# A change to a kernel

A Trainium2 kernel in raw Bass. Each change is traced through the code before it is run; then its result is given, and at the end why.

## The inputs

From the reference program:

~~~python
kernel_name = 'mk_flamingo_gated_d1_seqx_r4_05d586'
~~~

The reference program's inputs, by name, type and shape:

~~~text
x: float32 [16, 128, 256]
ctx_1024: float32 [16, 128, 256]
fside_BxS2_0: float32 [16, 128]
itok_BxS2_0_7: int32 [16, 128]
mask_BxS2_bf0: bool [16, 128]
g_xattn: float32 [1]
g_ffn: float32 [1]
L0_xattn_Wq: float32 [256, 256]
L0_xattn_Wk_b: float32 [8, 256, 256]
L0_xattn_Wv_b: float32 [8, 256, 256]
L0_xattn_Wo: float32 [256, 256]
L0_xattn_bo: float32 [256]
L0_ffn_w_router: float32 [256]
L0_ffn_W_qkv: float32 [768, 256]
L0_ffn_W_out: float32 [256, 256]
L0_ffn_g1: float32 [256]
L0_ffn_g2: float32 [256]
L0_ffn_W1: float32 [682, 256]
L0_ffn_W2: float32 [682, 256]
L0_ffn_W3: float32 [256, 682]
~~~

## The kernel

This version passes the check below. Parts that the changes do not touch are left out, as marked.

~~~python
import numpy as np
import concourse.bass as bass
from concourse import mybir
from contextlib import ExitStack
F32 = mybir.dt.float32
BF16 = mybir.dt.bfloat16
I32 = mybir.dt.int32
U32 = mybir.dt.uint32
U8 = mybir.dt.uint8
ALU = mybir.AluOpType
ACT = mybir.ActivationFunctionType
AX = mybir.AxisListType
P = 128
B = 16
D = 256
KC = D // P
H = 16
HD = D // H
G = 4
C = H // G
SLOT = P // G
E = 8
NTILE = B + E
DFF = 682
FC = 6
DFFP = FC * P
NEG = -float(2 ** 100)
SCALE = 1.0 / float(HD) ** 0.5
LN_EPS = 1e-5
RMS_EPS = 1e-6
NS = 2
NB = B // NS
UN = 4
def at_least(eng, sem, n):
    if not (isinstance(n, int) and n == 0):
        eng.wait_ge(sem, n)
def turns(eng, n, body):
    body(0)
    with eng.Fori(1, n) as i:
        body(i)
def build(nc, x, ctx_in, times, times_t, bucket_t, pad, pad_t, g_x, g_f, wq, wkv, wo, bo,
          w_router, wqkv_t, wout_t, g1, g2, w1t, w2t, w3t, out):
    stack = ExitStack()
    with stack:
        def sb(name, shape, dt=F32):
            return stack.enter_context(nc.sbuf_tensor(name, shape, dt))
        def pair(name, shape, dt=F32):
            return [sb(f"{name}{s}", shape, dt) for s in range(NS)]
        def sem(name):
            return stack.enter_context(nc.semaphore(name))
        def sems(name, n=NS):
            return [sem(f"{name}{s}") for s in range(n)]
        token_of_slot = nc.dram_tensor("token_of_slot", [NTILE * P, 1], F32, kind="Internal").ap()
        kv_sorted = nc.dram_tensor("kv_sorted", [NTILE * P, 2 * D], F32, kind="Internal").ap()
# ... lines 55 to 73 left out
        wo_pad = sb("wo_pad", [P, C, D])
        raw_qkv = sb("raw_qkv", [P, KC, 3 * D])
        wq2_pad = sb("wq2_pad", [P, KC, H * SLOT])
        wk2_pad = sb("wk2_pad", [P, KC, H * SLOT])
        wv2 = sb("wv2", [P, KC, D])
        wout_pad = sb("wout_pad", [P, C, D])
        raw_ff = sb("raw_ff", [P, 2, KC, DFF])
        w1_pad = sb("w1_pad", [P, KC, DFFP])
        w2_pad = sb("w2_pad", [P, KC, DFFP])
        w3_pad = sb("w3_pad", [P, FC, D])
        g1_col = sb("g1_col", [P, KC])
        g2_col = sb("g2_col", [P, KC])
        router_row = sb("router_row", [P, D])
        bias_row = sb("bias_row", [P, D])
# ... lines 88 to 148 left out
        x2 = pair("x2", [P, D])
        h2 = pair("h2", [P, D])
        h2_t = pair("h2_t", [P, KC, P])
        probs_flat = [t[:, :, :, :].rearrange("p g c m -> p (g c m)") for t in probs]
        tanh_a = [t[:, 0:DFFP] for t in probs_flat]
        silu_a = tanh_a
        hidden = [t[:, DFFP:2 * DFFP] for t in probs_flat]
        tile_kv = [probs_flat[0][:, j * 2 * D:(j + 1) * 2 * D] for j in range(UN)]
        tile_ctx = [probs_flat[1][:, j * D:(j + 1) * D] for j in range(UN)]
        tile_ctx_t = [probs_flat[1][:, (UN + j) * D:(UN + j + 1) * D].rearrange("p (k m) -> p k m", k=KC)
                      for j in range(2)]
        x3 = pair("x3", [P, D])
        y_out = pair("y_out", [P, D])
        banks = [stack.enter_context(nc.psum_tensor(f"bank{i}", [P, 512], F32)) for i in range(8)]
        def bank(s, g):
            return banks[4 * s + g]
        bucket_loaded = sem("bucket_loaded")
        small_loaded = sem("small_loaded")
        rows_loaded = sem("rows_loaded")
        weights_loaded = sem("weights_loaded")
        wkv_loaded = sem("wkv_loaded")
        pool_const = sem("pool_const")
# ... lines 171 to 216 left out
        scores_t_ready = sems("scores_t_ready")
        probs_ready = sems("probs_ready")
        pv_ready = sems("pv_ready")
        attn_t_ready = sems("attn_t_ready")
# ... lines 221 to 229 left out
        h2_t_ready = sems("h2_t_ready")
        ff_a_ready = sems("ff_a_ready")
        ff_b_ready = sems("ff_b_ready")
        tanh_ready = sems("tanh_ready")
        hidden_ready = sems("hidden_ready")
        ff_ready = sems("ff_ready")
        out_ready = sems("out_ready")
# ... lines 237 to 239 left out
        def _(sp):
            sp.dma_start(bucket_i[:, :], bucket_t).then_inc(bucket_loaded, 16)
            sp.dma_start(wkv_sb[:, :, :, :].rearrange("p a e n -> p (a e n)"), wkv).then_inc(wkv_loaded, 16)
            sp.wait_ge(table_filled, 16 * B)
            sp.dma_start(table_rows[:, :], token_of_slot.rearrange("(t m) o -> t (m o)", m=P)).then_inc(table_loaded, 16)
            def load_x(s, it):
                sp.dma_start(x_sb[s][:, :], x[bass.ds(NS * it + s, 1), :, :].rearrange("a p d -> (a p) d")
                             ).then_inc(x_loaded[s], 16)
            for s in range(NS):
                load_x(s, 0)
            def store_tiles(i):
                for j in range(UN):
                    sp.wait_ge(kv_copied[j], i + 1)
                    sp.dma_start(kv_sorted[bass.ds((UN * i + j) * P, P), :], tile_kv[j][:, :]).then_inc(kv_stored[j], 16)
            turns(sp, NTILE // UN, store_tiles)
            def half(it, s, has_x, has_z, more):
                if has_z:
                    sp.wait_ge(out_ready[s], it)
                    sp.dma_start(out[bass.ds(NS * (it - 1) + s, 1), :, :].rearrange("a p d -> (a p) d"), y_out[s][:, :]
                                 ).then_inc(out_stored[s], 16)
                if has_x and more:
                    sp.wait_ge(x_bias_ready[s], it + 1)
                    sp.wait_ge(xn_ready[s], it + 1)
                    load_x(s, it + 1)
            def rows(it, first=False, last=False, more=True):
                for s in range(NS):
                    half(it, s, not last, not first, more)
            rows(0, first=True)
            with sp.Fori(1, NB - 1) as it:
                rows(it)
            rows(NB - 1, more=False)
            rows(NB, last=True)
            for s in range(NS):
                sp.wait_ge(out_stored[s], 16 * NB)
            for j in range(UN):
                sp.wait_ge(kv_stored[j], 16 * (NTILE // UN))
        @block.gpsimd
        def _(pool):
# ... lines 278 to 315 left out
            for b in range(B):
                pool.indirect_dma_start(out=token_of_slot, out_offset=bass.IndirectOffsetOnAxis(ap=slot_u[:, b:b + 1], axis=0),
                                        in_=token_ids[:, b:b + 1], in_offset=None).then_inc(table_filled, 16)
            for s in range(NS):
                pool.memset(k_pad[s][:, :, :], 0.0)
# ... lines 321 to 330 left out
            def hold():
                pool.wait_ge(table_ready, 1)
            def carry(n):
                at_least(pool, pool_carried, n)
                pool.tensor_tensor(pool_held[:, :], neg_half[0:1, 0:1], neg_half[0:1, 0:1], ALU.add).then_inc(pool_carried, 1)
            def gather_tiles(i):
# ... lines 337 to 340 left out
                for j in range(UN):
                    pool.wait_ge(index_ready, i + 1)
                    at_least(pool, ctx_turned[j], i)
                    carry(UN * i + j)
                    pool.indirect_dma_start(out=tile_ctx[j][:, :], out_offset=None, in_=ctx_in,
                                            in_offset=bass.IndirectOffsetOnAxis(ap=tile_index[:, j:j + 1], axis=0)
                                            ).then_inc(ctx_gathered[j], 16)
            turns(pool, NTILE // UN, gather_tiles)
            def gather_kv(s, it):
                pool.tensor_copy(kv_index[s][:, :], slot_u[:, bass.ds(NS * it + s, 1)]).then_inc(kv_index_ready[s], 1)
                pool.wait_ge(kv_index_ready[s], it + 1)
                carry(NTILE + NS * it + s)
                pool.indirect_dma_start(out=kv_raw[s][:, :], out_offset=None, in_=kv_sorted,
                                        in_offset=bass.IndirectOffsetOnAxis(ap=kv_index[s][:, 0:1], axis=0)
                                        ).then_inc(kv_gathered[s], 16)
            def spread_kv(s, it):
                pool.tensor_copy(k_pad[s][:, :, 0:HD], kv_raw[s][:, 0:D].rearrange("p (h d) -> p h d", h=H)
                                 ).then_inc(k_pad_ready[s], 1)
                pool.tensor_copy(v1[s][:, :, 0:HD], kv_raw[s][:, D:2 * D].rearrange("p (h d) -> p h d", h=H)
                                 ).then_inc(v1_ready[s], 1)
            def add_bias(s, it):
                pool.wait_ge(x_loaded[s], 16 * it + 16)
                at_least(pool, x1_ready[s], it)
                pool.tensor_tensor(x_bias[s][:, :], x_sb[s][:, :], bias_row[:, :], ALU.add).then_inc(x_bias_ready[s], 1)
            def power(s, it, k):
                if k == 0:
                    at_least(pool, h2_ready[s], it)
                pool.wait_ge(pow_asked[s], 3 * it + k + 1)
                if k == 0:
                    pool.wait_ge(kv_gathered[s], 16 * it + 16)
                    at_least(pool, k_in_psum[s], 2 * it)
                    at_least(pool, pv_ready[s], 2 * it)
                pool.tensor_tensor(pow_out[s][:, :], pow_in[s][:, :], neg_half[:, :], ALU.pow).then_inc(pow_ready[s], 1)
            for j in range(UN):
# ... lines 375 to 377 left out
            pool.wait_ge(weights_ready, 1)
            def half(it, s, has_x, y_it, more):
                if has_x:
                    power(s, it, 0)
                    spread_kv(s, it)
                    add_bias(s, it)
                    if more:
                        hold()
                        pool.wait_ge(v1_ready[s], it + 1)
                        gather_kv(s, it + 1)
                if y_it is not None:
                    power(1 - s, y_it, 2)
                if has_x:
                    power(s, it, 1)
            def rows(it, first=False, last=False, more=True):
                half(it, 0, not last, None if first else it - 1, more)
                if not last:
                    half(it, 1, True, it, more)
            rows(0, first=True)
            with pool.Fori(1, NB - 1) as it:
                rows(it)
            rows(NB - 1, more=False)
            rows(NB, last=True)
        @block.scalar
        def _(act):
            act.dma_start(gates_raw[:, 0:1], g_x.rearrange("(a n) -> a n", a=1).to_broadcast([P, 1])).then_inc(small_loaded, 16)
            act.dma_start(gates_raw[:, 1:2], g_f.rearrange("(a n) -> a n", a=1).to_broadcast([P, 1])).then_inc(small_loaded, 16)
            act.dma_start(g1_col[:, :], g1).then_inc(small_loaded, 16)
            act.dma_start(g2_col[:, :], g2).then_inc(small_loaded, 16)
            act.dma_start(time_cols[:, :], times_t).then_inc(small_loaded, 16)
            act.dma_start(pad_cols[:, :], pad_t).then_inc(small_loaded, 16)
            act.dma_start(router_row[:, :], w_router.rearrange("(a n) -> a n", a=1).to_broadcast([P, D])).then_inc(small_loaded, 16)
            act.dma_start(bias_row[:, :], bo.rearrange("(a n) -> a n", a=1).to_broadcast([P, D])).then_inc(small_loaded, 16)
            act.dma_start(time_rows[:, :], times.rearrange("(a b) t -> a (b t)", a=1).to_broadcast([P, B * P])).then_inc(rows_loaded, 16)
            act.dma_start(pad_rows[:, :], pad.rearrange("(a b) t -> a (b t)", a=1).to_broadcast([P, B * P])).then_inc(rows_loaded, 16)
            act.dma_start(raw_q[:, :, :], wq.rearrange("(k p) n -> p k n", p=P)).then_inc(weights_loaded, 16)
            act.dma_start(raw_qkv[:, :, :], wqkv_t.rearrange("(k p) n -> p k n", p=P)).then_inc(weights_loaded, 16)
            act.dma_start(raw_ff[:, 0, :, :], w1t.rearrange("(k p) n -> p k n", p=P)).then_inc(weights_loaded, 16)
            act.dma_start(raw_ff[:, 1, :, :], w2t.rearrange("(k p) n -> p k n", p=P)).then_inc(weights_loaded, 16)
            act.dma_start(w3_pad[:, 0:FC - 1, :], w3t[0:(FC - 1) * P, :].rearrange("(k p) n -> p k n", p=P)).then_inc(weights_loaded, 16)
            act.wait_ge(dve_const, 1)
            for g in range(G):
                for dst, src in ((wo_pad, wo), (wout_pad, wout_t)):
                    act.dma_start(dst[SLOT * g:SLOT * g + HD, :, :],
                                  src.rearrange("(c g j) n -> g j c n", c=C, g=G)[g]).then_inc(weights_loaded, 16)
            act.dma_start(w3_pad[0:DFF - (FC - 1) * P, FC - 1, :], w3t[(FC - 1) * P:DFF, :]).then_inc(weights_loaded, 16)
            act.wait_ge(small_loaded, 16 * 8)
            act.activation(gates[:, :], gates_raw[:, :], ACT.Tanh).then_inc(gates_ready, 1)
            def copy_tiles(i):
                for j in range(UN):
                    act.wait_ge(ctx_turned[j], i + 1)
                    act.activation(tile_ctx_t[j % 2][:, :, :], banks[j % 2][:, 0:D].rearrange("p (k m) -> p k m", k=KC),
                                   ACT.Copy).then_inc(ctx_t_ready[j], 1)
            turns(act, NTILE // UN, copy_tiles)
            def three(t):
                return t.rearrange("p (k m) -> p k m", k=KC)
            def copy_xn(s, it):
                act.wait_ge(xn_in_psum[s], it + 1)
                act.activation(xn_t[s][:, :, :], three(bank(s, 0)[:, 0:D]), ACT.Copy).then_inc(xn_t_ready[s], 1)
            def copy_qk(s, u):
                act.wait_ge(q_in_psum[s], u + 1)
                act.activation(q_t[s][:, :, :], bank(s, 1)[:, :].rearrange("p (c m) -> p c m", c=C),
                               ACT.Copy).then_inc(q_t_ready[s], 1)
                act.wait_ge(k_in_psum[s], u + 1)
                act.activation(k_t[s][:, :, :], bank(s, 2)[:, :].rearrange("p (c m) -> p c m", c=C),
                               ACT.Identity, bias=minus_one_rows[:, 0:1]).then_inc(k_t_ready[s], 1)
            def copy_v(s, it):
                act.wait_ge(v_in_psum[s], it + 1)
                act.activation(v2[s][:, :, 0:HD], bank(s, 3)[:, 0:D].rearrange("p (h d) -> p h d", h=H),
                               ACT.Copy).then_inc(v2_ready[s], 1)
            def exponentials(s, u):
                act.wait_ge(scores_t_ready[s], u + 1)
                for g in range(G):
                    act.activation(probs[s][:, g, :, :], bank(s, g)[:, :].rearrange("p (c m) -> p c m", c=C),
                                   ACT.Exp, scale=SCALE).then_inc(probs_ready[s], 1)
            def copy_h(s, it):
                act.wait_ge(h_in_psum[s], it + 1)
                act.activation(h_t[s][:, :, :], three(bank(s, 3)[:, 0:D]), ACT.Copy).then_inc(h_t_ready[s], 1)
            def copy_h2(s, it):
                act.wait_ge(h2_in_psum[s], it + 1)
                act.activation(h2_t[s][:, :, :], three(bank(s, 0)[:, 0:D]), ACT.Copy).then_inc(h2_t_ready[s], 1)
            def tanh_half(s, it):
                act.wait_ge(ff_a_ready[s], it + 1)
                act.activation(tanh_a[s][:, 0:512], bank(s, 1)[:, :], ACT.Tanh, scale=0.5)
                act.activation(tanh_a[s][:, 512:DFFP], bank(s, 2)[:, 0:DFFP - 512], ACT.Tanh, scale=0.5
                               ).then_inc(tanh_ready[s], 1)
            def half(it, s, has_x, y_it):
                t = 1 - s
                if y_it is not None:
                    copy_h(t, y_it)
                    copy_qk(t, 2 * y_it + 1)
                    copy_v(t, y_it)
                if has_x:
                    copy_xn(s, it)
                    copy_qk(s, 2 * it)
                if y_it is not None:
                    exponentials(t, 2 * y_it + 1)
                if has_x:
                    exponentials(s, 2 * it)
                if y_it is not None:
                    copy_h2(t, y_it)
                    tanh_half(t, y_it)
            def rows(it, first=False, last=False):
                half(it, 0, not last, None if first else it - 1)
                if not last:
                    half(it, 1, True, it)
            rows(0, first=True)
            with act.Fori(1, NB) as it:
                rows(it)
            rows(NB, last=True)
        @block.tensor
        def _(pe):
            pe.wait_ge(consts_ready, 1)
            pe.wait_ge(onehot_ready, 1)
            pe.matmul(banks[6][:, 0:P], before_b[:, :], onehot_b[:, :, :], start=True, stop=True)
            pe.matmul(banks[7][:, 0:P], ones_b[:, :], onehot_b[:, :, :], start=True, stop=True).then_inc(counts_ready, 1)
            pe.wait_ge(table_loaded, 16)
            pe.transpose(banks[5][:, 0:NTILE], table_rows[:, :], ident[0:NTILE, 0:NTILE]).then_inc(table_turned, 1)
            def turn(dst, src):
                for k in range(KC):
                    ins = pe.transpose(dst[:, k * P:(k + 1) * P], src[:, k * P:(k + 1) * P], ident[:, :])
                return ins
            def turn_tile(j, i):
                pe.wait_ge(ctx_gathered[j], 16 * i + 16)
                turn(banks[j % 2], tile_ctx[j]).then_inc(ctx_turned[j], 1)
            def project_tile(j, i):
                expert = nc.tensor.value_load(expert_i[0:1, bass.ds(UN * i + j, 1)], min_val=0, max_val=E - 1)
                pe.wait_ge(ctx_t_ready[j], i + 1)
                at_least(pe, kv_copied[j], i)
                for k in range(KC):
                    ins = pe.matmul(banks[2 + j][:, :], tile_ctx_t[j % 2][:, k, :],
                                    wkv_sb[:, k, bass.ds(expert, 1), :].rearrange("p a n -> p (a n)"),
                                    start=(k == 0), stop=(k == KC - 1))
                ins.then_inc(kv_in_psum[j], 1)
# ... lines 512 to 514 left out
            def tiles(i):
                turn_tile(0, i)
                for j in range(UN):
                    if j + 1 < UN:
                        if j + 1 >= 2:
                            pe.wait_ge(ctx_t_ready[j - 1], i + 1)
                        turn_tile(j + 1, i)
                    project_tile(j, i)
            turns(pe, NTILE // UN, tiles)
            def turn_xn(s, it):
                pe.wait_ge(xn_ready[s], it + 1)
                turn(bank(s, 0), xn[s]).then_inc(xn_in_psum[s], 1)
            def project_pad(dst, w, act_t):
                for c in range(C):
                    for k in range(KC):
                        ins = pe.matmul(dst[:, c * P:(c + 1) * P], w[:, k, c * P:(c + 1) * P], act_t[:, k, :],
                                        start=(k == 0), stop=(k == KC - 1))
                return ins
            def q_and_k_layer1(s, it):
                pe.wait_ge(k_pad_ready[s], it + 1)
                for c in range(C):
                    ins = pe.transpose(bank(s, 2)[:, c * P:(c + 1) * P],
                                       k_pad[s][:, G * c:G * c + G, :].rearrange("p g w -> p (g w)"), ident[:, :])
                ins.then_inc(k_in_psum[s], 1)
                pe.wait_ge(xn_t_ready[s], it + 1)
                project_pad(bank(s, 1), wq_pad, xn_t[s]).then_inc(q_in_psum[s], 1)
            def head(t, c, g):
                return t[SLOT * g:SLOT * g + SLOT, c, :]
            def four(m):
                return m[:, :].unsqueeze(1).to_broadcast([P, C, P])
            def scores(s, u):
                pe.wait_ge(masks_ready[s], u + 1)
                pe.wait_ge(q_t_ready[s], u + 1)
                pe.wait_ge(k_t_ready[s], u + 1)
                for g in range(G):
                    pe.matmul(bank(s, g)[:, :].rearrange("p (c m) -> p c m", c=C), ident_b[:, :], four(neg_l[s]),
                              start=True, stop=False, skip_group_check=True)
                for c in range(C):
                    for g in range(G):
                        ins = pe.matmul(bank(s, g)[:, c * P:(c + 1) * P], head(q_t[s], c, g), head(k_t[s], c, g),
                                        start=False, stop=(c == C - 1), skip_group_check=True)
                ins.then_inc(scores_ready[s], 1)
            def turn_max(s, u):
                pe.wait_ge(max_ready[s], u + 1)
                for c in range(C):
                    ins = pe.transpose(bank(s, 0)[:, c * P:(c + 1) * P],
                                       max_pad[s][:, c, :, :].rearrange("p g w -> p (g w)"), ident[:, :])
                ins.then_inc(max_in_psum[s], 1)
            def scores_turned(s, u):
                for g in (1, 2, 3, 0):
                    if g == 0:
                        pe.wait_ge(q_aug_ready[s], u + 1)
                    pe.matmul(bank(s, g)[:, :].rearrange("p (c m) -> p c m", c=C), ident_b[:, :], four(neg_t[s]),
                              start=True, stop=False, skip_group_check=True)
                for c in range(C):
                    for g in range(G):
                        ins = pe.matmul(bank(s, g)[:, c * P:(c + 1) * P], head(k_t[s], c, g), head(q_aug[s], c, g),
                                        start=False, stop=(c == C - 1), skip_group_check=True)
                ins.then_inc(scores_t_ready[s], 1)
            def weigh_values(s, u, v):
                for g in range(G):
                    pe.wait_ge(probs_ready[s], G * u + g + 1)
                    for c in range(C):
                        ins = pe.matmul(bank(s, 0)[SLOT * g:SLOT * g + SLOT, c * P:(c + 1) * P], v[s][:, G * c + g, :],
                                        probs[s][:, g, c, :], start=True, stop=True)
                ins.then_inc(pv_ready[s], 1)
            def mix_heads(s, u, w):
                pe.wait_ge(attn_t_ready[s], u + 1)
                for c in range(C):
                    ins = pe.matmul(bank(s, 2)[:, 0:D], attn_t[s][:, c, :], w[:, c, :], start=(c == 0), stop=(c == C - 1))
                ins.then_inc(mixed_ready[s], 1)
            def turn_score(s, it):
                pe.wait_ge(score_ready[s], it + 1)
                pe.transpose(bank(s, 0)[:, 0:P], score_wide[s][:, :], ident[:, :]).then_inc(score_in_psum[s], 1)
            def turn_h(s, it):
                pe.wait_ge(h_ready[s], it + 1)
                turn(bank(s, 3), h[s]).then_inc(h_in_psum[s], 1)
            def qkv_layer2(s, it):
                pe.wait_ge(h_t_ready[s], it + 1)
                project_pad(bank(s, 1), wq2_pad, h_t[s]).then_inc(q_in_psum[s], 1)
                project_pad(bank(s, 2), wk2_pad, h_t[s]).then_inc(k_in_psum[s], 1)
                for k in range(KC):
                    ins = pe.matmul(bank(s, 3)[:, 0:D], h_t[s][:, k, :], wv2[:, k, :], start=(k == 0), stop=(k == KC - 1))
                ins.then_inc(v_in_psum[s], 1)
            def turn_h2(s, it):
                pe.wait_ge(h2_ready[s], it + 1)
                turn(bank(s, 0), h2[s]).then_inc(h2_in_psum[s], 1)
            def ff_place(s, n, first, second):
                return (bank(s, first)[:, n * P:(n + 1) * P] if n < 4 else bank(s, second)[:, (n - 4) * P:(n - 3) * P])
            def ff_up(s, it):
                pe.wait_ge(h2_t_ready[s], it + 1)
                for w, first, second, done in ((w1_pad, 1, 2, ff_a_ready), (w2_pad, 3, 0, ff_b_ready)):
                    for n in range(FC):
                        for k in range(KC):
                            ins = pe.matmul(ff_place(s, n, first, second), w[:, k, n * P:(n + 1) * P], h2_t[s][:, k, :],
                                            start=(k == 0), stop=(k == KC - 1))
                    ins.then_inc(done[s], 1)
            def ff_down(s, it):
                pe.wait_ge(hidden_ready[s], it + 1)
                for n in range(FC):
                    ins = pe.matmul(bank(s, 3)[:, 0:D], hidden[s][:, n * P:(n + 1) * P], w3_pad[:, n, :],
                                    start=(n == 0), stop=(n == FC - 1))
                ins.then_inc(ff_ready[s], 1)
            pe.wait_ge(weights_ready, 1)
            pe.wait_ge(consts_ready, 1 + 2 * NS)
            def half(it, s, has_x, y_it, has_z):
                t = 1 - s
                has_y = y_it is not None
                if has_y:
                    turn_h(t, y_it)
                    turn_score(t, y_it)
                    qkv_layer2(t, y_it)
                if has_z:
                    ff_down(s, it - 1)
                if has_x:
                    turn_xn(s, it)
                    q_and_k_layer1(s, it)
                if has_y:
                    pe.wait_ge(v2_ready[t], y_it + 1)
                    scores(t, 2 * y_it + 1)
                if has_x:
                    at_least(pe, out_ready[s], it)
                    scores(s, 2 * it)
                if has_y:
                    turn_max(t, 2 * y_it + 1)
                    scores_turned(t, 2 * y_it + 1)
                if has_x:
                    turn_max(s, 2 * it)
                    scores_turned(s, 2 * it)
                if has_y:
                    weigh_values(t, 2 * y_it + 1, v2)
                if has_x:
                    pe.wait_ge(v1_ready[s], it + 1)
                    weigh_values(s, 2 * it, v1)
                if has_y:
                    mix_heads(t, 2 * y_it + 1, wout_pad)
                if has_x:
                    mix_heads(s, 2 * it, wo_pad)
                if has_y:
                    turn_h2(t, y_it)
                    ff_up(t, y_it)
            def rows(it, first=False, last=False):
                half(it, 0, not last, None if first else it - 1, not first)
                if not last:
                    half(it, 1, True, it, not first)
            rows(0, first=True)
            with pe.Fori(1, NB) as it:
                rows(it)
            rows(NB, last=True)
            ff_down(1, NB - 1)
        @block.vector
        def _(dve):
            dve.memset(wo_pad[:, :, :], 0.0)
            dve.memset(wout_pad[:, :, :], 0.0)
            dve.memset(w3_pad[:, FC - 1, :], 0.0).then_inc(dve_const, 1)
            dve.wait_ge(bucket_loaded, 16)
            for e in range(E):
                ins = dve.tensor_scalar(onehot[:, e, :], bucket_i[:, :], float(e), None, ALU.is_equal)
            ins.then_inc(route, 1)
            dve.wait_ge(route, 1)
# ... lines 675 to 700 left out
            dve.tensor_tensor(rank[:, :, :], rank[:, :, :], onehot[:, :, :], ALU.mult).then_inc(route, 1)
            dve.tensor_scalar(expert_i[:, :], expert_f[:, :], float(E - 1), None, ALU.min).then_inc(experts_ready, 1)
            dve.wait_ge(route, 12)
            dve.tensor_reduce(slot_f[:, :], rank[:, :, :].rearrange("p e b -> p b e"), AX.X, ALU.add).then_inc(route, 1)
            dve.wait_ge(route, 13)
            dve.tensor_copy(slot_u[:, :], slot_f[:, :]).then_inc(slots_ready, 1)
            for t in (wq_pad, wq2_pad, wk2_pad):
                dve.memset(t[:, :, :], 0.0)
            for t in (w1_pad, w2_pad):
                ins = dve.memset(t[:, :, DFF:DFFP], 0.0)
            ins.then_inc(dve_const, 1)
            dve.wait_ge(dve_const, 2)
            dve.wait_ge(weights_loaded, 16 * (6 + 2 * G))
            dve.wait_ge(small_loaded, 16 * 8)
            def padded(t, k):
                return t[:, k, :].rearrange("p (h w) -> p h w", h=H)[:, :, 0:HD]
            def heads(t):
                return t.rearrange("p (h d) -> p h d", h=H)
            for k in range(KC):
                dve.tensor_copy(padded(wq_pad, k), heads(raw_q[:, k, :]))
                dve.tensor_scalar(padded(wq2_pad, k), heads(raw_qkv[:, k, 0:D]), g1_col[:, k:k + 1], None, ALU.mult)
                dve.tensor_scalar(padded(wk2_pad, k), heads(raw_qkv[:, k, D:2 * D]), g1_col[:, k:k + 1], None, ALU.mult)
                dve.tensor_scalar(wv2[:, k, :], raw_qkv[:, k, 2 * D:3 * D], g1_col[:, k:k + 1], None, ALU.mult)
                dve.tensor_scalar(w1_pad[:, k, 0:DFF], raw_ff[:, 0, k, :], g2_col[:, k:k + 1], None, ALU.mult)
                dve.tensor_scalar(w2_pad[:, k, 0:DFF], raw_ff[:, 1, k, :], g2_col[:, k:k + 1], None, ALU.mult)
            dve.wait_ge(rows_loaded, 32)
            dve.tensor_scalar(open_rows[:, :], pad_rows[:, :], -NEG, NEG, ALU.mult, ALU.add)
            dve.tensor_scalar(open_cols[:, :], pad_cols[:, :], -NEG, NEG, ALU.mult, ALU.add)
            dve.wait_ge(gates_ready, 1)
            dve.tensor_scalar(bias_row[:, :], bias_row[:, :], gates[:, 0:1], None, ALU.mult).then_inc(weights_ready, 1)
            dve.wait_ge(weights_ready, 1)
            dve.wait_ge(table_turned, 1)
            dve.tensor_copy(table_cols[:, :], banks[5][:, 0:NTILE]).then_inc(table_ready, 1)
            def copy_tiles(i):
                for j in range(UN):
                    dve.wait_ge(kv_in_psum[j], i + 1)
                    at_least(dve, kv_stored[j], 16 * i)
                    dve.tensor_copy(tile_kv[j][:, :], banks[2 + j][:, :]).then_inc(kv_copied[j], 1)
            turns(dve, NTILE // UN, copy_tiles)
            X_STEPS, Y_STEPS, Z_STEPS = 15, 8, 2
            ROW_STEPS = X_STEPS + Y_STEPS + Z_STEPS
            base, count = [0] * NS, [0] * NS
            def step(s, ins):
                count[s] += 1
                ins.then_inc(dve_step[s], 1)
            def last_step(s):
                dve.wait_ge(dve_step[s], base[s] + count[s])
            def moments(s, src):
                step(s, dve.bn_stats(stats[s][:, :], src))
                last_step(s)
                dve.memset(dve_held[:, :], 0.0)
                step(s, dve.bn_aggr(mean_var[s][:, :], stats[s][:, :]))
                last_step(s)
                step(s, dve.tensor_scalar(pow_in[s][:, 0:1], mean_var[s][:, 1:2], LN_EPS, None, ALU.add))
                last_step(s)
                dve.scalar_tensor_tensor(pow_in[s][:, 1:2], pow_in[s][:, 0:1], RMS_EPS, mean_var[s][:, 1:2],
                                         ALU.mult, ALU.add).then_inc(pow_asked[s], 1)
            def time_masks(s, it):
                b = NS * it + s
                t_row = time_rows[:, bass.ds(b * P, P)]
                t_col = time_cols[:, bass.ds(b, 1)]
                step(s, dve.scalar_tensor_tensor(neg_l[s][:, :], t_row, t_col, open_rows[:, bass.ds(b * P, P)],
                                                 ALU.is_le, ALU.mult))
                dve.tensor_scalar(neg_t[s][:, :], t_row, t_col, open_cols[:, bass.ds(b, 1)], ALU.is_ge, ALU.mult
                                  ).then_inc(masks_ready[s], 1)
                last_step(s)
                step(s, dve.tensor_reduce(any_open[s][:, :], neg_l[s][:, :], AX.X, ALU.max))
            def normalise_x(s, it):
                dve.wait_ge(pow_ready[s], 3 * it + 1)
                last_step(s)
                step(s, dve.scalar_tensor_tensor(q_rstd[s][:, :], any_open[s][:, :], 0.0, pow_out[s][:, 0:1],
                                                 ALU.is_equal, ALU.mult))
                last_step(s)
                dve.tensor_scalar(xn[s][:, :], x_sb[s][:, :], mean_var[s][:, 0:1], q_rstd[s][:, 0:1],
                                  ALU.subtract, ALU.mult).then_inc(xn_ready[s], 1)
            def maxima(s, u):
                dve.wait_ge(scores_ready[s], u + 1)
                for g in range(G):
                    ins = dve.tensor_reduce(max_pad[s][:, :, g, HD], bank(s, g)[:, :].rearrange("p (c m) -> p c m", c=C),
                                            AX.X, ALU.max)
                ins.then_inc(max_ready[s], 1)
            def join_max(s, u):
                dve.wait_ge(max_in_psum[s], u + 1)
                dve.tensor_tensor(q_aug[s][:, :, :], bank(s, 0)[:, :].rearrange("p (c m) -> p c m", c=C), q_t[s][:, :, :],
                                  ALU.add).then_inc(q_aug_ready[s], 1)
            def divide(s, u):
                dve.wait_ge(pv_ready[s], u + 1)
                step(s, dve.transpose(mixed_blocks[s][:, :, :].rearrange("p h w -> p (h w)"), bank(s, 0)[:, :]))
                last_step(s)
                step(s, dve.reciprocal(denom[s][:, :].unsqueeze(2), mixed_blocks[s][:, :, HD:HD + 1]))
                last_step(s)
                step(s, dve.tensor_tensor(attn_blocks[s][:, :, 0:HD], mixed_blocks[s][:, :, 0:HD],
                                          denom[s][:, :].unsqueeze(2).to_broadcast([P, H, HD]), ALU.mult))
                last_step(s)
                dve.transpose(attn_t[s][:, :, :].rearrange("p c m -> p (c m)"),
                              attn_blocks[s][:, :, :].rearrange("p h w -> p (h w)")).then_inc(attn_t_ready[s], 1)
            def residual1(s, it):
                dve.wait_ge(mixed_ready[s], 2 * it + 1)
                dve.wait_ge(x_bias_ready[s], it + 1)
                step(s, dve.scalar_tensor_tensor(x1[s][:, :], bank(s, 2)[:, 0:D], gates[:, 0:1], x_bias[s][:, :],
                                                 ALU.mult, ALU.add))
                last_step(s)
                dve.memset(dve_held[:, :], 0.0).then_inc(x1_ready[s], 1)
            def normalise_x1(s, it):
                dve.wait_ge(pow_ready[s], 3 * it + 2)
                step(s, dve.tensor_scalar(y[s][:, :], x1[s][:, :], mean_var[s][:, 0:1], pow_out[s][:, 0:1],
# ... lines 807 to 814 left out
            def rank_masks(s, it):
                dve.wait_ge(score_in_psum[s], it + 1)
                row, col = bank(s, 0)[:, 0:P], score[s][:, 0:1]
                dve.scalar_tensor_tensor(mask_a[s][:, :], row, col, later_neg[:, :], ALU.is_le, ALU.mult)
                step(s, dve.tensor_scalar(mask_b[s][:, :], row, col, NEG, ALU.is_lt, ALU.mult))
                last_step(s)
                step(s, dve.tensor_tensor(neg_l[s][:, :], mask_a[s][:, :], mask_b[s][:, :], ALU.min))
                last_step(s)
                dve.scalar_tensor_tensor(mask_a[s][:, :], row, col, earlier_neg[:, :], ALU.is_ge, ALU.mult)
                step(s, dve.tensor_scalar(mask_b[s][:, :], row, col, NEG, ALU.is_gt, ALU.mult))
                last_step(s)
                dve.tensor_tensor(neg_t[s][:, :], mask_a[s][:, :], mask_b[s][:, :], ALU.min).then_inc(masks_ready[s], 1)
            def residual2(s, it):
                dve.wait_ge(mixed_ready[s], 2 * it + 2)
                step(s, dve.tensor_tensor(x2[s][:, :], bank(s, 2)[:, 0:D], y[s][:, :], ALU.add))
                last_step(s)
                step(s, dve.tensor_tensor_reduce(junk[s][:, :], x2[s][:, :], x2[s][:, :], 1.0 / D, 0.0, ALU.mult,
                                                 ALU.add, score[s][:, 0:1]))
                last_step(s)
                dve.tensor_scalar(pow_in[s][:, :], score[s][:, 0:1].to_broadcast([P, 2]), RMS_EPS, None, ALU.add
                                  ).then_inc(pow_asked[s], 1)
            def normalise_x2(s, it):
                dve.wait_ge(pow_ready[s], 3 * it + 3)
                dve.tensor_scalar(h2[s][:, :], x2[s][:, :], pow_out[s][:, 0:1], None, ALU.mult).then_inc(h2_ready[s], 1)
            def swiglu(s, it):
                dve.wait_ge(tanh_ready[s], it + 1)
                dve.scalar_tensor_tensor(silu_a[s][:, 0:512], tanh_a[s][:, 0:512], 1.0, bank(s, 1)[:, :], ALU.add, ALU.mult)
                step(s, dve.scalar_tensor_tensor(silu_a[s][:, 512:DFFP], tanh_a[s][:, 512:DFFP], 1.0,
                                                 bank(s, 2)[:, 0:DFFP - 512], ALU.add, ALU.mult))
                dve.wait_ge(ff_b_ready[s], it + 1)
                last_step(s)
                dve.scalar_tensor_tensor(hidden[s][:, 0:512], bank(s, 3)[:, :], 0.5, silu_a[s][:, 0:512], ALU.mult, ALU.mult)
                dve.scalar_tensor_tensor(hidden[s][:, 512:DFFP], bank(s, 0)[:, 0:DFFP - 512], 0.5, silu_a[s][:, 512:DFFP],
                                         ALU.mult, ALU.mult).then_inc(hidden_ready[s], 1)
            def residual3(s, it):
                dve.wait_ge(ff_ready[s], it + 1)
                step(s, dve.tensor_tensor(x3[s][:, :], bank(s, 3)[:, 0:D], x2[s][:, :], ALU.add))
                at_least(dve, out_stored[s], 16 * it)
                last_step(s)
                dve.scalar_tensor_tensor(y_out[s][:, :], x3[s][:, :], gates[:, 1:2], x1[s][:, :], ALU.mult, ALU.add
                                         ).then_inc(out_ready[s], 1)
            dve.wait_ge(consts_ready, 1 + 2 * NS)
            def half(it, s, has_x, y_it, has_z):
                t = 1 - s
                has_y = y_it is not None
                if has_z:
                    swiglu(s, it - 1)
                if has_x:
                    dve.wait_ge(x_loaded[s], 16 * it + 16)
                    moments(s, x_sb[s][:, :])
                    time_masks(s, it)
                if has_y:
                    rank_masks(t, y_it)
                if has_x:
                    normalise_x(s, it)
                if has_z:
                    residual3(s, it - 1)
                if has_y:
                    maxima(t, 2 * y_it + 1)
                    join_max(t, 2 * y_it + 1)
                if has_x:
                    maxima(s, 2 * it)
                    join_max(s, 2 * it)
                if has_y:
                    divide(t, 2 * y_it + 1)
                if has_x:
                    divide(s, 2 * it)
                if has_y:
                    residual2(t, y_it)
                    normalise_x2(t, y_it)
                if has_x:
                    residual1(s, it)
                    moments(s, x1[s][:, :])
                    normalise_x1(s, it)
            def rows(it, first=False, last=False):
                count[:] = [0, 0]
                if not first:
                    base[0], base[1] = ROW_STEPS * it - Z_STEPS, ROW_STEPS * it - Y_STEPS - Z_STEPS
                half(it, 0, not last, None if first else it - 1, not first)
                if not last:
                    half(it, 1, True, it, not first)
                    assert count[0] == ROW_STEPS - Z_STEPS * first, count
                    assert count[1] == (X_STEPS if first else ROW_STEPS), count
            rows(0, first=True)
            with dve.Fori(1, NB) as it:
                rows(it)
            rows(NB, last=True)
            swiglu(1, NB - 1)
            residual3(1, NB - 1)
_ORDER = ["x", "ctx", "times", "times_t", "bucket_t", "pad", "pad_t", "g_x", "g_f", "wq", "wkv", "wo", "bo",
          "w_router", "wqkv_t", "wout_t", "g1", "g2", "w1t", "w2t", "w3t"]
def kernel(x, ctx_1024, fside_BxS2_0, itok_BxS2_0_7, mask_BxS2_bf0, g_xattn, g_ffn, L0_xattn_Wq, L0_xattn_Wk_b,
           L0_xattn_Wv_b, L0_xattn_Wo, L0_xattn_bo, L0_ffn_w_router, L0_ffn_W_qkv, L0_ffn_W_out, L0_ffn_g1,
# ... lines 908 to 914 left out
    data = {
# ... lines 916 to 919 left out
        "wqkv_t": lay(np.asarray(L0_ffn_W_qkv).T), "wout_t": lay(np.asarray(L0_ffn_W_out).T),
        "g1": lay(np.asarray(L0_ffn_g1).reshape(KC, P).T), "g2": lay(np.asarray(L0_ffn_g2).reshape(KC, P).T), "w1t": lay(np.asarray(L0_ffn_W1).T),
        "w2t": lay(np.asarray(L0_ffn_W2).T), "w3t": lay(np.asarray(L0_ffn_W3).T),
    }
    nc = bacc.Bacc("TRN2", target_bir_lowering=False, num_devices=1)
    arrays, args = {}, []
    for name in _ORDER:
        arrays[f"in_{name}"] = data[name]
        args.append(nc.dram_tensor(f"in_{name}", data[name].shape, mybir.dt.from_np(data[name].dtype),
                                   kind="ExternalInput").ap())
    args.append(nc.dram_tensor("out_0", (B, P, D), F32, kind="ExternalOutput").ap())
# ... lines 931 to 934 left out
~~~

## The check

Each version is built for the chip and then run in the instruction-level simulator with its race detector on. The run must end, and the outputs must be finite and agree with the reference within bounds. A version can fail by a data race, a semaphore race, a deadlock, NaN or inf, wrong values, a read of memory that it has not written, or a refusal by the build. The simulator fills memory that was never written with NaN and refuses most reads of bytes that still belong to an earlier tile.

## Change 1, to the kernel above

~~~diff
--- before.py
+++ after.py
@@ -77,7 +77,6 @@
         wk2_pad = sb("wk2_pad", [P, KC, H * SLOT])
         wv2 = sb("wv2", [P, KC, D])
         wout_pad = sb("wout_pad", [P, C, D])
-        raw_ff = sb("raw_ff", [P, 2, KC, DFF])
         w1_pad = sb("w1_pad", [P, KC, DFFP])
         w2_pad = sb("w2_pad", [P, KC, DFFP])
         w3_pad = sb("w3_pad", [P, FC, D])
@@ -152,7 +151,7 @@
         probs_flat = [t[:, :, :, :].rearrange("p g c m -> p (g c m)") for t in probs]
         tanh_a = [t[:, 0:DFFP] for t in probs_flat]
         silu_a = tanh_a
-        hidden = [t[:, DFFP:2 * DFFP] for t in probs_flat]
+        hidden = pair("hidden", [P, DFFP])
         tile_kv = [probs_flat[0][:, j * 2 * D:(j + 1) * 2 * D] for j in range(UN)]
         tile_ctx = [probs_flat[1][:, j * D:(j + 1) * D] for j in range(UN)]
         tile_ctx_t = [probs_flat[1][:, (UN + j) * D:(UN + j + 1) * D].rearrange("p (k m) -> p k m", k=KC)
@@ -412,8 +411,8 @@
             act.dma_start(pad_rows[:, :], pad.rearrange("(a b) t -> a (b t)", a=1).to_broadcast([P, B * P])).then_inc(rows_loaded, 16)
             act.dma_start(raw_q[:, :, :], wq.rearrange("(k p) n -> p k n", p=P)).then_inc(weights_loaded, 16)
             act.dma_start(raw_qkv[:, :, :], wqkv_t.rearrange("(k p) n -> p k n", p=P)).then_inc(weights_loaded, 16)
-            act.dma_start(raw_ff[:, 0, :, :], w1t.rearrange("(k p) n -> p k n", p=P)).then_inc(weights_loaded, 16)
-            act.dma_start(raw_ff[:, 1, :, :], w2t.rearrange("(k p) n -> p k n", p=P)).then_inc(weights_loaded, 16)
+            act.dma_start(w1_pad[:, :, 0:DFF], w1t.rearrange("(k p) n -> p k n", p=P)).then_inc(weights_loaded, 16)
+            act.dma_start(w2_pad[:, :, 0:DFF], w2t.rearrange("(k p) n -> p k n", p=P)).then_inc(weights_loaded, 16)
             act.dma_start(w3_pad[:, 0:FC - 1, :], w3t[0:(FC - 1) * P, :].rearrange("(k p) n -> p k n", p=P)).then_inc(weights_loaded, 16)
             act.wait_ge(dve_const, 1)
             for g in range(G):
@@ -434,10 +433,11 @@
             def copy_xn(s, it):
                 act.wait_ge(xn_in_psum[s], it + 1)
                 act.activation(xn_t[s][:, :, :], three(bank(s, 0)[:, 0:D]), ACT.Copy).then_inc(xn_t_ready[s], 1)
-            def copy_qk(s, u):
+            def copy_q(s, u):
                 act.wait_ge(q_in_psum[s], u + 1)
                 act.activation(q_t[s][:, :, :], bank(s, 1)[:, :].rearrange("p (c m) -> p c m", c=C),
                                ACT.Copy).then_inc(q_t_ready[s], 1)
+            def copy_k(s, u):
                 act.wait_ge(k_in_psum[s], u + 1)
                 act.activation(k_t[s][:, :, :], bank(s, 2)[:, :].rearrange("p (c m) -> p c m", c=C),
                                ACT.Identity, bias=minus_one_rows[:, 0:1]).then_inc(k_t_ready[s], 1)
@@ -464,12 +464,15 @@
             def half(it, s, has_x, y_it):
                 t = 1 - s
                 if y_it is not None:
-                    copy_h(t, y_it)
-                    copy_qk(t, 2 * y_it + 1)
+                    copy_q(t, 2 * y_it + 1)
+                    copy_k(t, 2 * y_it + 1)
+                if has_x:
+                    copy_xn(s, it)
+                if y_it is not None:
                     copy_v(t, y_it)
                 if has_x:
-                    copy_xn(s, it)
-                    copy_qk(s, 2 * it)
+                    copy_k(s, 2 * it)
+                    copy_q(s, 2 * it)
                 if y_it is not None:
                     exponentials(t, 2 * y_it + 1)
                 if has_x:
@@ -477,6 +480,8 @@
                 if y_it is not None:
                     copy_h2(t, y_it)
                     tanh_half(t, y_it)
+                if has_x:
+                    copy_h(s, it)
             def rows(it, first=False, last=False):
                 half(it, 0, not last, None if first else it - 1)
                 if not last:
@@ -530,12 +535,13 @@
                         ins = pe.matmul(dst[:, c * P:(c + 1) * P], w[:, k, c * P:(c + 1) * P], act_t[:, k, :],
                                         start=(k == 0), stop=(k == KC - 1))
                 return ins
-            def q_and_k_layer1(s, it):
+            def turn_k(s, it):
                 pe.wait_ge(k_pad_ready[s], it + 1)
                 for c in range(C):
                     ins = pe.transpose(bank(s, 2)[:, c * P:(c + 1) * P],
                                        k_pad[s][:, G * c:G * c + G, :].rearrange("p g w -> p (g w)"), ident[:, :])
                 ins.then_inc(k_in_psum[s], 1)
+            def q_layer1(s, it):
                 pe.wait_ge(xn_t_ready[s], it + 1)
                 project_pad(bank(s, 1), wq_pad, xn_t[s]).then_inc(q_in_psum[s], 1)
             def head(t, c, g):
@@ -572,9 +578,9 @@
                                         start=False, stop=(c == C - 1), skip_group_check=True)
                 ins.then_inc(scores_t_ready[s], 1)
             def weigh_values(s, u, v):
-                for g in range(G):
-                    pe.wait_ge(probs_ready[s], G * u + g + 1)
-                    for c in range(C):
+                pe.wait_ge(probs_ready[s], G * u + G)
+                for c in range(C):
+                    for g in range(G):
                         ins = pe.matmul(bank(s, 0)[SLOT * g:SLOT * g + SLOT, c * P:(c + 1) * P], v[s][:, G * c + g, :],
                                         probs[s][:, g, c, :], start=True, stop=True)
                 ins.then_inc(pv_ready[s], 1)
@@ -589,10 +595,11 @@
             def turn_h(s, it):
                 pe.wait_ge(h_ready[s], it + 1)
                 turn(bank(s, 3), h[s]).then_inc(h_in_psum[s], 1)
-            def qkv_layer2(s, it):
+            def q_and_k_layer2(s, it):
                 pe.wait_ge(h_t_ready[s], it + 1)
                 project_pad(bank(s, 1), wq2_pad, h_t[s]).then_inc(q_in_psum[s], 1)
                 project_pad(bank(s, 2), wk2_pad, h_t[s]).then_inc(k_in_psum[s], 1)
+            def v_layer2(s, it):
                 for k in range(KC):
                     ins = pe.matmul(bank(s, 3)[:, 0:D], h_t[s][:, k, :], wv2[:, k, :], start=(k == 0), stop=(k == KC - 1))
                 ins.then_inc(v_in_psum[s], 1)
@@ -601,39 +608,40 @@
                 turn(bank(s, 0), h2[s]).then_inc(h2_in_psum[s], 1)
             def ff_place(s, n, first, second):
                 return (bank(s, first)[:, n * P:(n + 1) * P] if n < 4 else bank(s, second)[:, (n - 4) * P:(n - 3) * P])
-            def ff_up(s, it):
-                pe.wait_ge(h2_t_ready[s], it + 1)
-                for w, first, second, done in ((w1_pad, 1, 2, ff_a_ready), (w2_pad, 3, 0, ff_b_ready)):
-                    for n in range(FC):
-                        for k in range(KC):
-                            ins = pe.matmul(ff_place(s, n, first, second), w[:, k, n * P:(n + 1) * P], h2_t[s][:, k, :],
-                                            start=(k == 0), stop=(k == KC - 1))
+            def ff_up(s, w, first, second, chunks, done=None):
+                for n in chunks:
+                    for k in range(KC):
+                        ins = pe.matmul(ff_place(s, n, first, second), w[:, k, n * P:(n + 1) * P], h2_t[s][:, k, :],
+                                        start=(k == 0), stop=(k == KC - 1))
+                if done is not None:
                     ins.then_inc(done[s], 1)
-            def ff_down(s, it):
+            def ff_down(s, it, chunks):
                 pe.wait_ge(hidden_ready[s], it + 1)
-                for n in range(FC):
+                for n in chunks:
                     ins = pe.matmul(bank(s, 3)[:, 0:D], hidden[s][:, n * P:(n + 1) * P], w3_pad[:, n, :],
-                                    start=(n == 0), stop=(n == FC - 1))
-                ins.then_inc(ff_ready[s], 1)
+                                    start=(n == 0), stop=(n == FC - 1), skip_group_check=True)
+                if chunks[-1] == FC - 1:
+                    ins.then_inc(ff_ready[s], 1)
             pe.wait_ge(weights_ready, 1)
             pe.wait_ge(consts_ready, 1 + 2 * NS)
             def half(it, s, has_x, y_it, has_z):
                 t = 1 - s
                 has_y = y_it is not None
                 if has_y:
-                    turn_h(t, y_it)
-                    turn_score(t, y_it)
-                    qkv_layer2(t, y_it)
-                if has_z:
-                    ff_down(s, it - 1)
-                if has_x:
+                    q_and_k_layer2(t, y_it)
+                if has_x:
+                    if has_z:
+                        pe.wait_ge(hidden_ready[s], it)
                     turn_xn(s, it)
-                    q_and_k_layer1(s, it)
+                    turn_k(s, it)
+                if has_y:
+                    v_layer2(t, y_it)
+                if has_x:
+                    q_layer1(s, it)
                 if has_y:
                     pe.wait_ge(v2_ready[t], y_it + 1)
                     scores(t, 2 * y_it + 1)
                 if has_x:
-                    at_least(pe, out_ready[s], it)
                     scores(s, 2 * it)
                 if has_y:
                     turn_max(t, 2 * y_it + 1)
@@ -648,11 +656,23 @@
                     weigh_values(s, 2 * it, v1)
                 if has_y:
                     mix_heads(t, 2 * y_it + 1, wout_pad)
+                if has_z:
+                    ff_down(s, it - 1, range(4))
                 if has_x:
                     mix_heads(s, 2 * it, wo_pad)
                 if has_y:
                     turn_h2(t, y_it)
-                    ff_up(t, y_it)
+                if has_z:
+                    ff_down(s, it - 1, range(4, FC))
+                if has_y:
+                    pe.wait_ge(h2_t_ready[t], y_it + 1)
+                    ff_up(t, w1_pad, 1, 2, range(FC), ff_a_ready)
+                    ff_up(t, w2_pad, 3, 0, range(4))
+                if has_x:
+                    turn_h(s, it)
+                    turn_score(s, it)
+                if has_y:
+                    ff_up(t, w2_pad, 3, 0, range(4, FC), ff_b_ready)
             def rows(it, first=False, last=False):
                 half(it, 0, not last, None if first else it - 1, not first)
                 if not last:
@@ -661,7 +681,7 @@
             with pe.Fori(1, NB) as it:
                 rows(it)
             rows(NB, last=True)
-            ff_down(1, NB - 1)
+            ff_down(1, NB - 1, range(FC))
         @block.vector
         def _(dve):
             dve.memset(wo_pad[:, :, :], 0.0)
@@ -721,8 +741,8 @@
                 dve.tensor_scalar(padded(wq2_pad, k), heads(raw_qkv[:, k, 0:D]), g1_col[:, k:k + 1], None, ALU.mult)
                 dve.tensor_scalar(padded(wk2_pad, k), heads(raw_qkv[:, k, D:2 * D]), g1_col[:, k:k + 1], None, ALU.mult)
                 dve.tensor_scalar(wv2[:, k, :], raw_qkv[:, k, 2 * D:3 * D], g1_col[:, k:k + 1], None, ALU.mult)
-                dve.tensor_scalar(w1_pad[:, k, 0:DFF], raw_ff[:, 0, k, :], g2_col[:, k:k + 1], None, ALU.mult)
-                dve.tensor_scalar(w2_pad[:, k, 0:DFF], raw_ff[:, 1, k, :], g2_col[:, k:k + 1], None, ALU.mult)
+                dve.tensor_scalar(w1_pad[:, k, 0:DFF], w1_pad[:, k, 0:DFF], g2_col[:, k:k + 1], None, ALU.mult)
+                dve.tensor_scalar(w2_pad[:, k, 0:DFF], w2_pad[:, k, 0:DFF], g2_col[:, k:k + 1], None, ALU.mult)
             dve.wait_ge(rows_loaded, 32)
             dve.tensor_scalar(open_rows[:, :], pad_rows[:, :], -NEG, NEG, ALU.mult, ALU.add)
             dve.tensor_scalar(open_cols[:, :], pad_cols[:, :], -NEG, NEG, ALU.mult, ALU.add)
@@ -797,6 +817,7 @@
             def residual1(s, it):
                 dve.wait_ge(mixed_ready[s], 2 * it + 1)
                 dve.wait_ge(x_bias_ready[s], it + 1)
+                at_least(dve, out_ready[s], it)
                 step(s, dve.scalar_tensor_tensor(x1[s][:, :], bank(s, 2)[:, 0:D], gates[:, 0:1], x_bias[s][:, :],
                                                  ALU.mult, ALU.add))
                 last_step(s)
@@ -863,25 +884,23 @@
                     dve.wait_ge(x_loaded[s], 16 * it + 16)
                     moments(s, x_sb[s][:, :])
                     time_masks(s, it)
+                    normalise_x(s, it)
                 if has_y:
                     rank_masks(t, y_it)
-                if has_x:
-                    normalise_x(s, it)
+                    maxima(t, 2 * y_it + 1)
+                    join_max(t, 2 * y_it + 1)
+                if has_x:
+                    maxima(s, 2 * it)
+                    join_max(s, 2 * it)
+                if has_y:
+                    divide(t, 2 * y_it + 1)
+                if has_x:
+                    divide(s, 2 * it)
+                if has_y:
+                    residual2(t, y_it)
+                    normalise_x2(t, y_it)
                 if has_z:
                     residual3(s, it - 1)
-                if has_y:
-                    maxima(t, 2 * y_it + 1)
-                    join_max(t, 2 * y_it + 1)
-                if has_x:
-                    maxima(s, 2 * it)
-                    join_max(s, 2 * it)
-                if has_y:
-                    divide(t, 2 * y_it + 1)
-                if has_x:
-                    divide(s, 2 * it)
-                if has_y:
-                    residual2(t, y_it)
-                    normalise_x2(t, y_it)
                 if has_x:
                     residual1(s, it)
                     moments(s, x1[s][:, :])
~~~

### Trace

1. The diff, hunk by hunk.
- `raw_ff` is removed; `hidden` becomes its own pair of [128, 768] tensors instead of a slice of `probs_flat`.
- `w1t`, `w2t` load straight into `w1_pad[:, :, 0:DFF]`, `w2_pad[:, :, 0:DFF]`.
- ACT: `copy_qk` splits; `copy_h(s, it)` moves to the end of the half that produced `h`; `copy_xn` comes before `copy_v`, and `copy_k(s)` before `copy_q(s)`.
- PE: `turn_k`/`q_layer1` and `q_and_k_layer2`/`v_layer2` split; `weigh_values` waits for all four `probs_ready` and swaps its loops; `ff_up` and `ff_down` take chunks; `turn_h`, `turn_score` move to the half's end; `hidden_ready[s]` is waited before `turn_xn`; the `out_ready` wait before `scores` goes.
- DVE: in-place scaling of `w1_pad`, `w2_pad`; `residual1` waits `out_ready`; `normalise_x` precedes `rank_masks`; `residual3` follows `normalise_x2`.

2. Space. Removed: 2*2*682*4 = 10912 bytes per partition. Added: 2*768*4 = 6144. Use shrinks.

3. Weight loading. Does the DMA collide with the pad memset? The memset covers columns 682..767 of each k, the DMA 0..681: disjoint bytes. The increments are still q, qkv, w1, w2, w3, eight strips and the w3 tail: 14 = `6 + 2 * G`. DVE waits for 16*14 and for `small_loaded` at 128 before scaling. Input and output are the same addresses, element for element, so even the two-port mode, which the Trainium skill on VectorE warns about for partial overlap, has no shifted overlap here. PE reads after `weights_ready`.

4. The `hidden` move. `swiglu(s, it-1)` writes `hidden[s]` before any `ff_down` read, which waits `hidden_ready[s] >= it`. The earlier `ff_down(s, it-2)` finished before `residual3(s, it-2)` passed `ff_ready`, earlier on DVE. `exponentials(s, 2*it)` may now overwrite `probs[s]` while `ff_down` is pending, but `hidden` no longer lies there. `silu_a` does: its last reader increments `hidden_ready`, which PE waits on before `turn_xn`, far before `scores_t_ready[s]`.

5. Bank (s,0..3) reuse after the removed `out_ready` wait, at it = 1, s = 0. Old contents are the row-0 ff products in banks 1, 2 (a) and 3, 0 (b). Tanh reads of 1 and 2 end in `tanh_ready`; DVE reads all four in `swiglu(0,0)`, ending `hidden_ready[0] = 1`. PE waits for 1 before `turn_xn` (bank 0), `turn_k` (bank 2), `q_layer1` (bank 1) and `scores` (bank 3). Every reader is covered.

6. Late `ff_down` in bank (s,3). Does it meet the exponentials' read? `weigh_values(s, 2*it)` waits `probs_ready[s] >= 4*(2*it)+4`, so the g = 3 read is over. Chunks 0..3 accumulate, then `mix_heads(s)` uses bank (s,2) and `turn_h2(t)` bank (t,0), then chunks 4, 5. By the Trainium skill's PSUM page `first_mm` clears only its own 2 KiB bank, so the open sum survives; `skip_group_check=True` is set on it. Next writer of bank (s,3) is `turn_h(s, it)`, waiting `h_ready`. The deciding line in `normalise_x1` is partly unseen, but it comes after `residual1`, which waits `out_ready[s] >= it`, after `residual3` read the bank. On the last row `has_x` is false; bank (0,3) then holds only the b product, covered by `hidden_ready[0] >= 8`.

7. `turn_score(s)` in bank (s,0): the last reader is the first transpose in `divide(s)`, followed by `last_step` and then `residual1`. The final `ff_up` chunks go to bank (t,0), where `copy_h2` has read: `h2_t_ready[t]` is waited. In the next half, `q_and_k_layer2` writes banks 1 and 2: bank 1 was read by exponentials, bank 2 by `residual1`. `v_layer2` writes bank 3 after `h_t_ready`, kept by PE program order. `scores` on bank (s,0) waits `masks_ready`, after `rank_masks` read it; bank 3 waits `v2_ready`.

8. `weigh_values` loop order: each matmul has start and stop, and the outputs are 16 disjoint blocks. A start on quadrant g clears bits only; no later one adds. The same values result.

9. ACT operand reuse. `copy_k(s, 2*it)` overwrites `k_t[s]`, last read by `scores_turned(s, 2*it-1)`; ACT passed its `scores_t_ready` a half earlier. `copy_h(s, it)` overwrites `h_t[s]`, last read by `v_layer2(s, it-1)`, whose `v_in_psum` ACT waited for in `copy_v`. `q_t[s]` was read by `join_max`, before the same `scores_t_ready`.

10. DVE data and counts. `residual3(s, it-1)` needs `x2[s]`, `x1[s]` of the previous row. `residual2(t)` touches the other slot; `residual1(s, it)` comes later and waits `out_ready[s] >= it`, which this very `residual3` raised. Steps per slot stay 15+8+2, since only their order changes; `last_step` uses the running count. Row 0 gives count[0] = 23 = 25-2 and count[1] = 15, so both asserts hold; bases 25*it-2 and 25*it-10 match. `pow_asked[s]` order per slot is unchanged.

11. Cycle hunt, half(1,0), t = 1. PE: `q_and_k_layer2(1)` needs `h_t_ready[1]`, from ACT's last call of half(0,1), whose input PE made there after `ff_up(0)` chunks. ACT's `tanh_half(0)` before it needs `ff_a_ready[0]`, issued earlier than `turn_h(1)`. Then `hidden_ready[0]` needs `ff_b_ready[0]`, already issued. `turn_xn` needs `normalise_x`, which needs Pool `power(0,1,0)`: h2_ready[0] >= 1, k_in_psum[0] >= 2, pv_ready[0] >= 2, all from half(0,1). `turn_k` needs `spread_kv`, next on Pool. ACT order copy_q(1), copy_k(1), copy_xn(0), copy_v(1), copy_k(0), copy_q(0) follows PE's production order exactly.

12. The late part. `ff_ready[0]` needs `turn_h2(1)`, which needs `normalise_x2(1)`, ahead of `residual3` on DVE, and `attn_t_ready[0]`, from `divide(0)`, also ahead. Pool's `power(1, 0, 2)` precedes `power(0, 1, 1)`, and DVE asks in that order. SP waits `out_ready[0] >= 1`, then reloads `x_sb[0]` for row 2, needed only a row later. `residual3(s, it-1)` waits `out_stored >= 16*(it-1)`, whose store SP issued a row earlier. No circle.

13. Ends. First half: no y, no z; PE runs `turn_h(0,0)`, ACT `copy_h(0,0)`. Row NB: only y for slot 1 and z for slot 0; afterwards `swiglu(1)`, `ff_down(1, 7, range(6))`, `residual3(1)`. `chunks[-1]` is 5 on the closing call, 3 on the first part, so `ff_ready` rises once per row.

14. Weighing. No fault was followed to a failure. The riskiest access is the split `ff_down` in bank (s,3), closed by `pe.wait_ge(probs_ready[s], G * u + G)` before it and `at_least(dve, out_ready[s], it)` after it. What remains is how conservatively strided pad memset and DMA are compared, though their bytes are disjoint. The forecast is that the version passes.

Verdict before the run: it passes the check (chance of passing: 90 in 100).

### Result

The version passed the check.

## Why change 1 passed

A near version failed with a data race:

~~~text
RaceCondition: Single-core race (core 0)
WRITE(x10) without proper synchronization with prior op READ(x10) which is DVE instruction #198, but this WRITE is only synchronized with DVE instructions through #197.
[cut]
~~~

From that version to this one:

~~~diff
--- before.py
+++ after.py
@@ -818,4 +818,5 @@
                 dve.wait_ge(mixed_ready[s], 2 * it + 1)
                 dve.wait_ge(x_bias_ready[s], it + 1)
+                at_least(dve, out_ready[s], it)
                 step(s, dve.scalar_tensor_tensor(x1[s][:, :], bank(s, 2)[:, 0:D], gates[:, 0:1], x_bias[s][:, :],
                                                  ALU.mult, ALU.add))
~~~

The place most easily broken is `x1[s]`. The last instruction of `residual3(s, it-1)` reads `x1[s][:, :]` and carries `.then_inc(out_ready[s], 1)`. The change puts `residual3` directly before `residual1(s, it)`, whose first instruction overwrites `x1[s]`.

Before the change PE ran `at_least(pe, out_ready[s], it)` ahead of `scores(s, 2 * it)`, and DVE's `maxima` waited on `scores_ready`. That chain ordered the read before the later write, and the change removes it. `mixed_ready[s]` cannot replace it: `mix_heads(s, 2 * it, wo_pad)` depends on `divide(s, 2 * it)`, which DVE issues before `residual3`. `x_bias_ready[s]` does not depend on that read either.

The new `at_least(dve, out_ready[s], it)` closes it. The near version differs only by that line, and its message reports a WRITE of `x10` not synchronized with a READ by DVE instruction #198. The tensor is `x1` of slot 0. The pair is likely the final read of `residual3` and the first write of `residual1`, with #197 likely the `x3` step that `last_step(s)` covers.

The rule comes from the message: here the later write on the same engine needs a wait or an explicit drain that covers the earlier read. The Trainium skill's VectorE page measures stale same-engine read-after-write, not this write-after-read, so harm on a chip is not shown (not run).

The trace in hindsight. The forecast was right. Step 10 decided it: `residual3(s, it-1)` needs `x1[s]`, and `residual1(s, it)` waits for the `out_ready[s]` that it raised. Step 14 credits that wait to bank (s,3), though `residual3`'s own `last_step(s)` already orders the bank read; the wait's indispensable work is on `x1[s]`.

Step 11 is false in "follows PE's production order exactly". PE issues `turn_k(s, it)` before `v_layer2(t, y_it)`, while ACT runs `copy_v(t, y_it)` before `copy_k(s, 2 * it)`. No cycle follows, since neither PE call waits for those copies.

Step 6 leaned on the partly unseen `normalise_x1`. The pass settles for the simulator that step, and step 14's doubt about the strided pad memset and DMA.

To carry over. When a reordering on VectorE puts the last reader of a reused buffer just before its next writer, and a wait on another engine is removed with it, check that a wait or an explicit drain ahead of the writer still covers that reader; the checker asks for this even within one engine.
